# A change to a kernel

A Trainium2 kernel in Tile for eight cores. Each change is traced through the code before it is run; then its result is given, and at the end why.

## The inputs

From the reference program:

~~~python
kernel_name = 'mk_macaron_d1_jaxref_r4_3ccc56'
~~~

The reference program's inputs, by name, type and shape, before any split over the cores:

~~~text
L0_attn_x: bfloat16 [8, 512, 256]
L0_attn_wq_w: bfloat16 [256, 256]
L0_attn_wk_w: bfloat16 [256, 256]
L0_attn_wv_w: bfloat16 [256, 256]
L0_attn_q_norm_w: bfloat16 [256]
L0_attn_k_norm_w: bfloat16 [256]
L0_attn_alpha_w: bfloat16 [1, 16384]
L0_attn_theta_w: bfloat16 [1, 16384]
L0_attn_eta_w: bfloat16 [1, 16384]
L0_attn_mem_w0: bfloat16 [512, 256]
L0_attn_mem_w1: bfloat16 [256, 512]
L0_attn_mem_ln_w: bfloat16 [256]
L0_ffn_router_w: bfloat16 [256, 8]
L0_ffn_router_b: bfloat16 [8]
L0_ffn_sw1: bfloat16 [256, 512]
L0_ffn_sb1: bfloat16 [512]
L0_ffn_sw2: bfloat16 [512, 256]
L0_ffn_sb2: bfloat16 [256]
L0_ffn_rw1: bfloat16 [8, 256, 512]
L0_ffn_rb1: bfloat16 [8, 512]
L0_ffn_rw2: bfloat16 [8, 512, 256]
L0_ffn_rb2: bfloat16 [8, 256]
~~~

## The kernel

This version passes the check below. Parts that the changes do not touch are left out, as marked.

~~~python
from concourse import mybir
from concourse.masks import make_identity
BF = mybir.dt.bfloat16
F32 = mybir.dt.float32
I32 = mybir.dt.int32
ALU = mybir.AluOpType
ACT = mybir.ActivationFunctionType
AX = mybir.AxisListType.X
G8 = [list(range(8))]
AXES = ("core_a", "core_b", "hbm")
NCH = 8
NKA, NEA, NFILL = 8, 5, 5
MAGIC = 1585592812.0 + 30000.0
RP, RQ, RC = 3.335, 5.0016, 0.375
def input_shard_spec():
    return {
        "L0_attn_x": (AXES, None, None),
        "L0_attn_mem_w0": (AXES, None),
        "L0_attn_mem_w1": (None, AXES),
    }
def kernel(tc, ins, outs):
    nc = tc.nc
    out = outs[0]
    I = lambda n: ins["L0_" + n][:]
    V, S, P, T = nc.vector, nc.scalar, nc.gpsimd, nc.tensor
    with nc.allow_low_precision(reason="per-partition partial sums rounded once to bf16"), tc.sbuf_pool(name="const", bufs=1) as cp, tc.sbuf_pool(name="wk", bufs=1) as wk, \
            tc.sbuf_pool(name="wk2", bufs=2) as wk2, tc.sbuf_pool(name="sm", bufs=2) as sm, \
            tc.psum_pool(name="ps", bufs=1) as pp:
        UPT = ["hps", "ysum"]
        def ct(shape, dt, name):
            return cp.tile(shape, dt, name=name)
        X0 = ct([128, 4, 256], BF, "X0")
        nc.sync.dma_start(out=X0[:], in_=I("attn_x")[0].rearrange("(j p) d -> p j d", p=128))
        warm = ct([128, 1], F32, "warm")
        V.memset(warm[:], 0.0)
# ... lines 36 to 38 left out
        rbr = ct([1, 8], BF, "rbr")
        nc.sync.dma_start(out=rbr[:], in_=I("ffn_router_b").unsqueeze(0))
        b1raw = ct([36, 128], BF, "b1raw")
        b2 = ct([9, 256], BF, "b2")
        nc.sync.dma_start(out=b1raw[0:32], in_=I("ffn_rb1").rearrange("e (m p) -> (e m) p", p=128))
        nc.sync.dma_start(out=b1raw[32:36], in_=I("ffn_sb1").rearrange("(m p) -> m p", p=128))
        nc.sync.dma_start(out=b2[0:8], in_=I("ffn_rb2"))
        nc.sync.dma_start(out=b2[8:9], in_=I("ffn_sb2").unsqueeze(0))
        w1 = [ct([128, 2, 512], BF, f"w1_{e}") for e in range(9)]
        w2 = [ct([128, 4, 256], BF, f"w2_{e}") for e in range(9)]
        wraw = {nm: ct([128, 2, 256], BF, f"w{nm}raw") for nm in ("q", "k", "v")}
        m0raw = ct([64, 256], BF, "m0raw")
        m1raw = ct([128, 2, 64], BF, "m1raw")
        aw = ct([128, 3, 256], BF, "aw")
        nraw = ct([1, 2, 256], BF, "nraw")
        lnraw = ct([2, 128], BF, "lnraw")
        def load_w(nm):
            nc.sync.dma_start(out=wraw[nm][:], in_=I(f"attn_w{nm}_w").rearrange("(k p) h -> p k h", p=128))
        for e in range(9):
            s1 = I("ffn_rw1")[e] if e < 8 else I("ffn_sw1")
# ... lines 59 to 64 left out
            if e == 6:
                nc.sync.dma_start(out=nraw[:, 0, :], in_=I("attn_q_norm_w").unsqueeze(0))
                nc.sync.dma_start(out=nraw[:, 1, :], in_=I("attn_k_norm_w").unsqueeze(0))
                nc.sync.dma_start(out=lnraw[:], in_=I("attn_mem_ln_w").rearrange("(k p) -> k p", p=128))
                nc.sync.dma_start(out=m0raw[:], in_=I("attn_mem_w0"))
                nc.sync.dma_start(out=m1raw[:], in_=I("attn_mem_w1").rearrange("(k p) h -> p k h", p=128))
        for i, nm in enumerate(("alpha", "eta", "theta")):
            for h in range(2):
                nc.sync.dma_start(out=aw[64 * h:64 * h + 64, i, :], in_=I(f"attn_{nm}_w")[0].rearrange("(n d) -> n d", d=256))
        load_w("q")
        ident = ct([128, 128], BF, "ident")
# ... lines 76 to 92 left out
        def rsq(dst, src, scale, eps, n):
            tmp = sm.tile([128, n], F32, name=f"rsq{n}")
            V.tensor_scalar(out=tmp[:], in0=src, scalar1=scale, scalar2=eps, op0=ALU.mult, op1=ALU.add)
            P.tensor_tensor(out=dst, in0=tmp[:], in1=mhalf[:].broadcast_to((128, n)), op=ALU.pow)
        class Cyc:
            def __init__(self, tags):
                self.tags, self.i = tags, 0
            def __call__(self, shape, dt, name):
                self.i += 1
                return pp.tile(shape, dt, name=name, tag=self.tags[self.i % len(self.tags)])
        pro_up, pro_dn = Cyc(["bu0", "bu1", "hps"]), Cyc(["ysum"])
        k0_ps, k1_ps = Cyc(["misc"]), Cyc(["yp0"])
        def tp(dst, src, k, m, q=pro_dn):
            t_ = q([128, 512], BF, "tpp")
            T.transpose(t_[0:m, 0:k], src, ident[0:k, 0:k])
            V.tensor_copy(dst, t_[0:m, 0:k])
        b1 = ct([128, 36], F32, "b1")
        wT = {nm: ct([128, 2, 256], BF, f"w{nm}T") for nm in ("q", "k", "v")}
        lnM = ct([128, 2], F32, "lnM0")
        nbc = ct([128, 2, 256], F32, "nbc")
        Wb = wk2.tile([128, 512], BF, name="Wb")
        M = wk2.tile([128, 512], F32, name="M")
        def prep_w(nm):
            for a in range(2):
                t_ = pro_dn([128, 256], BF, "tpp")
                for b in range(2):
                    T.transpose(t_[:, 128 * b:128 * b + 128], wraw[nm][:, b, 128 * a:128 * a + 128], ident[:])
                V.tensor_copy(wT[nm][:, a, :], t_[:])
        def prep_misc():
            tp(lnM[:], lnraw[:], 2, 128)
            nps = pro_dn([128, 512], F32, "nps")
            T.matmul(nps[:], lhsT=ones1[:], rhs=nraw[:].rearrange("o a d -> o (a d)"), start=True, stop=True)
            V.tensor_copy(nbc[:].rearrange("p a d -> p (a d)"), nps[:])
        def prep_mem():
            for k in range(2):
                tp(Wb[:, 64 * k:64 * k + 64], m0raw[:, 128 * k:128 * k + 128], 64, 128)
                dupw = sm.tile([128, 2, 64], BF, name="dupw")
                P.tensor_copy(dupw[:], m1raw[:, k, :].unsqueeze(1).broadcast_to((128, 2, 64)))
                tp(Wb[:, 256 + 128 * k:384 + 128 * k], dupw[:].rearrange("p a b -> p (a b)"), 128, 128)
            P.tensor_copy(Wb[:, 128:256], m1raw[:].rearrange("p a b -> p (a b)"))
            P.tensor_copy(M[:], Wb[:])
        xTs = ct([128, 4, 2, 128], BF, "xTs")
        wE = [ct([128, 9], F32, f"wE{j}") for j in range(4)]
        def ln_a(X):
            st = sm.tile([128, 6], F32, name="st")
            V.bn_stats(out=st[:], in_=X)
            mv = sm.tile([128, 2], F32, name="mv")
            V.bn_aggr(out=mv[:], in_=st[:])
            rstd = sm.tile([128, 1], F32, name="rstd")
            rsq(rstd[:], mv[:, 1:2], 1.0, 1e-5, 1)
            return mv, rstd
        def ln_b(X, mv, rstd):
            nmr = sm.tile([128, 1], F32, name="nmr")
            V.scalar_tensor_tensor(out=nmr[:], in0=mv[:, 0:1], scalar=-1.0, in1=rstd[:], op0=ALU.mult, op1=ALU.mult)
            hi = sm.tile([128, 256], BF, name="hi")
            V.tensor_scalar(out=hi[:], in0=X, scalar1=rstd[:], scalar2=nmr[:], op0=ALU.mult, op1=ALU.add)
            return nmr, hi
        def pre(j, X, acc, up, dn, tail=False, fast=False):
# ... lines 151 to 153 left out
            xf = wk.tile([128, 256], F32, name="xf")
            lo = wk.tile([128, 256], BF, name="lo")
# ... lines 156 to 170 left out
            xl = wk.tile([128, 2, 128], BF, name="xl")
# ... lines 172 to 176 left out
            for k in range(2):
                T.matmul(lgp[:], lhsT=xl[:, k, :], rhs=rw[:, k, :], start=False, stop=False)
            T.matmul(lgp[:], lhsT=ones1[:], rhs=rbr[:], start=False, stop=True)
            yield
            lg = sm.tile([128, 8], F32, name="lg")
            V.tensor_copy(lg[:], lgp[:])
            mx = sm.tile([128, 8], F32, name="mx")
            V.max(out=mx[:], in_=lg[:])
            d = sm.tile([128, 8], F32, name="d")
            V.tensor_scalar(out=d[:], in0=lg[:], scalar1=mx[:, 0:1], scalar2=None, op0=ALU.subtract)
            yield
            th = sm.tile([128, 8], F32, name="th")
            S.activation(th[:], d[:], ACT.Tanh, scale=0.5)
            yield
            den = sm.tile([128, 8], F32, name="den")
            V.tensor_scalar(out=den[:], in0=th[:], scalar1=-1.0, scalar2=1.0, op0=ALU.mult, op1=ALU.add)
            V.reciprocal(den[:], den[:])
            ex = sm.tile([128, 8], F32, name="ex")
            V.scalar_tensor_tensor(out=ex[:], in0=th[:], scalar=1.0, in1=den[:], op0=ALU.add, op1=ALU.mult)
            sme = sm.tile([128, 1], F32, name="sme")
            V.reduce_sum(out=sme[:], in_=ex[:], axis=AX)
# ... lines 198 to 202 left out
            wb = sm.tile([128, 9], BF, name="wb")
# ... lines 204 to 207 left out
            wTs = sm.tile([9, 128], BF, name="wTs")
            V.tensor_copy(wTs[:], wTp[0:9, :])
            yield
            bp = dn([128, 256], F32, "bp")
            T.matmul(bp[:], lhsT=wTs[:], rhs=b2[:], start=True, stop=True)
            V.tensor_tensor(out=acc, in0=bp[:], in1=X, op=ALU.add)
            yield
        def up_u(j, e, up, tag):
            u_ = up([128, 4, 128], F32, "up")
            for m in range(4):
                for k in range(2):
                    T.matmul(u_[:, m, :], lhsT=w1[e][:, k, 128 * m:128 * m + 128], rhs=xTs[:, j, k, :], start=(k == 0), stop=(k == 1))
            h1 = wk2.tile([128, 4, 128], BF, name="h1", tag=tag)
            for m in range(4):
                S.activation(h1[:, m, :], u_[:, m, :], ACT.Gelu, bias=b1[:, 4 * e + m:4 * e + m + 1])
            return h1
        def dn_u(e, h1, dn):
            d_ = dn([128, 256], F32, "dn")
            for m in range(4):
                T.matmul(d_[:], lhsT=h1[:, m, :], rhs=w2[e][:, m, :], start=(m == 0), stop=(m == 3))
            return d_
        def acc_u(j, e, d_, acc, fin):
            V.scalar_tensor_tensor(out=(fin if e == 8 else acc), in0=d_[:], scalar=wE[j][:, e:e + 1], in1=acc, op0=ALU.mult, op1=ALU.add)
        def experts(j, acc, fin, up, dn, tag="h1"):
            h1 = up_u(j, 0, up, tag)
            for e in range(9):
                yield "P"
                hn = up_u(j, e + 1, up, tag) if e < 8 else None
                d_ = dn_u(e, h1, dn)
                h1 = hn
                yield "D"
                acc_u(j, e, d_, acc, fin)
        def run(g):
            for _ in g:
                pass
        nrm_all = [ct([128, 8, 2], BF, f"nrm{t}") for t in range(NCH)]
        dln_all = [ct([128, 8, 2], F32, f"dln{t}") for t in range(NCH)]
        kk_all = [ct([128, 2048], BF, f"kka{t}") for t in range(NCH)]
        kT_all = [t_[:, 0:1024].rearrange("p (k R n) -> p k R n", k=2, R=8) for t_ in kk_all]
        ktm_all = [t_[:, 1024:2048].rearrange("p (b d) -> p b d", b=4) for t_ in kk_all]
        yr = [ct([128, 8, 128], BF, f"yr{t}") for t in range(2)]
        dyT_all = [ct([128, 2, 8, 64], BF, f"dyTa{t}") for t in range(2)]
# ... lines 250 to 253 left out
        fX = [kk_all[j][:].rearrange("p (R d) -> p R d", R=8) for j in range(4)]
        shared = [t_[:] for t_ in nrm_all + dln_all + kk_all + yr + dyT_all + dytm_all + sc_all + [fW0, fW1]]
        X1 = ct([128, 4, 256], F32, "X1")
        ktm = ct([128, 4, 256], BF, "ktm")
        kTo = ct([128, 8, 2, 64], BF, "kTo")
        VK = ct([128, 8, 2, 64], F32, "VK")
# ... lines 260 to 265 left out
        with tc.collective(replica_groups=G8, shared_outs=shared, sems=70) as cc:
            semi = [0]
            def bc(dst, src, acq, **kw):
                s_ = cc.sems[semi[0]]
                semi[0] += 1
                n = cc.remote_dma_broadcast_einops(dst, src, remote_sem=s_, **kw)
                cc.wait_inc(s_, n, acquire=[acq])
            def rms_a(nm, j, dn):
                ps = dn([128, 256], F32, "pj")
                for k in range(2):
                    T.matmul(ps[:], lhsT=xn2Ts[:, j, k, :], rhs=wT[nm][:, k, :], start=(k == 0), stop=(k == 1))
                th = wk.tile([128, 256], F32, name="pth")
                S.activation(th[:], ps[:], ACT.Tanh, scale=0.5)
                return ps, th
            def rms_b(ps, th):
                u = sm.tile([128, 256], F32, name="pu_")
                V.scalar_tensor_tensor(out=u[:], in0=th[:], scalar=1.0, in1=ps[:], op0=ALU.add, op1=ALU.mult)
                return u
            def rms_c(u):
                ms = sm.tile([128, 1], F32, name="ms")
                jk = wk.tile([128, 256], BF, name="junk")
                S.activation(jk[:], u[:], ACT.Square, accum_out=ms[:])
                return ms
            def rms_d(ms):
                r = sm.tile([128, 1], F32, name="pr")
                rsq(r[:], ms[:], 1.0 / 256, 4e-6, 1)
                return r
            def rms_e(widx, r, u, dst):
                V.scalar_tensor_tensor(out=dst, in0=u[:], scalar=r[:], in1=nbc[:, widx, :], op0=ALU.mult, op1=ALU.mult)
            def kv_block(j, up, dn):
                X = X1[:, j, :]
# ... lines 297 to 305 left out
                dots = sm.tile([128, 3], BF, name="dots")
                for i in range(3):
                    junk = sm.tile([128, 256], BF, name="junk2")
                    V.scalar_tensor_tensor(out=junk[:], in0=hi[:], scalar=1.0, in1=aw[:, i, :], op0=ALU.mult, op1=ALU.mult, accum_out=dots[:, i:i + 1])
                yield "P"
                ps, th = rms_a("k", j, dn)
                yield "XD"
                u = rms_b(ps, th)
                yield "P"
                ms = rms_c(u)
                kps = up([128, 512], F32, "kps")
                dps = kps[:, 256:262].rearrange("p (a b) -> p a b", b=3)
                for h in range(2):
                    T.matmul(dps[:, h, :], lhsT=hm[:, h, :], rhs=dots[:], start=True, stop=True)
                ps = kps[:, 0:256].rearrange("p (a b) -> p a b", b=128)
                for k in range(2):
                    for kk in range(2):
                        T.matmul(ps[:, k, :], lhsT=wT["v"][:, kk, 128 * k:128 * k + 128], rhs=xn2Ts[:, j, kk, :], start=(kk == 0), stop=(kk == 1))
                th = wk.tile([128, 2, 128], F32, name="vth")
                S.activation(th[:], ps, ACT.Tanh, scale=0.5)
                yield "XD"
                r = rms_d(ms)
                sc = sm.tile([128, 2, 3], F32, name="sc")
                V.tensor_copy(sc[:], dps)
                scs = sm.tile([128, 2, 2], F32, name="scs")
                V.tensor_copy(scs[:], sc[:, :, 0:2])
                bc(sc_all[j][:], scs[:].rearrange("p h i -> p (h i)"), sc_all[j][:], repeat="R p f -> S p R f")
                vv = wk.tile([128, 2, 128], F32, name="vv")
                V.scalar_tensor_tensor(out=vv[:], in0=th[:], scalar=1.0, in1=ps, op0=ALU.add, op1=ALU.mult)
                yield "XD"
                rms_e(1, r, u, ktm[:, j, :])
                for h in range(2):
                    t = 2 * j + h
                    bc(ktm_all[t], ktm[64 * h:64 * h + 64, j, :], ktm_all[t], repeat="R (a b) f -> S (R a) b f", sizes=dict(b=4))
                yield "P"
                t_ = up([128, 2, 128], BF, "tpk")
                for k in range(2):
                    T.transpose(t_[:, k, :], ktm[:, j, 128 * k:128 * k + 128], ident[:])
                S.copy(kTo[:, 2 * j:2 * j + 2].rearrange("p c k n -> p k c n"), t_[:].rearrange("p k (c n) -> p k c n", n=64))
                yield "XD"
                for h in range(2):
                    t = 2 * j + h
                    bc(kT_all[t], kTo[:, t], kT_all[t], repeat="R p k f -> S p k R f")
                for k in range(2):
                    V.scalar_tensor_tensor(out=VK[:, 2 * j:2 * j + 2, k, :], in0=vv[:, k, :].rearrange("p (c n) -> p c n", n=64), scalar=0.5, in1=kTo[:, 2 * j:2 * j + 2, k, :], op0=ALU.mult, op1=ALU.subtract)
                done[f"k{j}T"] = True
                yield 'XD'
                be = sm.tile([128, 4], F32, name="be")
                V.reduce_sum(out=be[:], in_=sc_all[j][:].rearrange("p R c -> p c R"), axis=AX)
                yield "P"
                tht = sm.tile([128, 4], F32, name="tht")
                S.activation(tht[:], be[:], ACT.Tanh, scale=0.5 / 8)
                tht2 = sm.tile([128, 2], F32, name="tht2")
# ... lines 359 to 365 left out
            def q_block(j, up, dn):
                ps, th = rms_a("q", j, dn)
                yield "XD"
                u = rms_b(ps, th)
                yield "P"
                ms = rms_c(u)
                yield "XD"
                r = rms_d(ms)
                yield "XD"
                rms_e(0, r, u, qtm[:, j, :])
                qb = sm.tile([128, 256], BF, name="qb")
                V.tensor_copy(qb[:], qtm[:, j, :])
                yield "P"
                t_ = up([128, 2, 128], BF, "tpq")
                for k in range(2):
                    T.transpose(t_[:, k, :], qb[:, 128 * k:128 * k + 128], ident[:])
                S.copy(qT[:, j], t_[:])
                yield "XD"
                V.tensor_tensor(out=qtm[:, j, :], in0=qtm[:, j, :], in1=X1[:, j, :], op=ALU.add)
            done, cur = {}, [0]
            class Thread:
                def __init__(self, items):
                    self.items, self.g, self.kind, self.win = list(items), None, None, -1
                def pick(self):
                    if self.g is None:
                        for it in self.items:
                            if it[3] is None or done.get(it[3]):
                                self.items.remove(it)
                                self.name, self.g, self.kind, _ = it
                                return
                def ready(self, cls=None):
                    self.pick()
                    if self.g is None or ("X" in self.kind and self.win == cur[0]):
                        return False
                    return cls is None or cls in self.kind
                def step(self):
                    self.win = cur[0]
                    try:
                        self.kind = next(self.g)
                    except StopIteration:
                        done[self.name] = True
                        self.g = None
            def window():
                cur[0] += 1
            def pump(th_, cls=None, n=1):
                for _ in range(n):
                    if not th_.ready(cls):
                        return
                    th_.step()
            def finish(name, *ths):
                while not done.get(name):
                    window()
                    for th_ in ths:
                        if not done.get(name):
                            pump(th_)
            bg_up, bg_dn, bg_k = Cyc(["bu0"]), Cyc(["bd"]), Cyc(["bu1"])
            def blk(j):
                return X1[:, j, :]
            p_ps = Cyc(["misc", "yp0"])
            tp(b1[:], b1raw[:], 36, 128)
            for j in range(4):
                run(pre(j, X0[:, j, :], blk(j), p_ps, p_ps))
            run(experts(0, blk(0), blk(0), Cyc(["hps", "bu1"]), Cyc(["yp1"]), "h1"))
            prep_w("k")
            prep_w("v")
            prep_misc()
            prep_mem()
            prep_w("q")
            K0 = kv_block(0, k0_ps, k0_ps)
            for _ in range(NKA):
                next(K0)
            E1 = experts(1, blk(1), blk(1), bg_up, bg_dn, "h1b")
            for _ in range(1 + 2 * NEA):
                next(E1)
            man = tc.manual_schedule()
            man.__enter__()
            Et = Thread([("f1", E1, "P", None), ("f2", experts(2, blk(2), blk(2), bg_up, bg_dn, "h1b"), "P", "f1"), ("f3", experts(3, blk(3), blk(3), bg_up, bg_dn, "h1b"), "P", "f2")])
            kv = [kv_block(j, bg_k, bg_k) for j in range(4)]
            qb = [q_block(j, bg_k, bg_k) for j in range(4)]
            Kt = Thread([("k1", kv[1], "D", "f1"), ("k2", kv[2], "D", "f2"), ("k3", kv[3], "D", "f3"), ("q0", qb[0], "P", "f1"), ("q1", qb[1], "P", "k1"), ("q2", qb[2], "P", "k2"), ("q3", qb[3], "P", "k3")])
            while not done.get("k0T"):
                next(K0)
                pump(Et)
            for _ in range(NFILL):
                window()
                pump(Et, "D")
                pump(Et, "P")
                pump(Kt)
            run(K0)
            epsr = ct([2, 64], BF, "epsr")
            ones2b = ct([2, 128], BF, "ones2b")
            V.memset(ones2b[:], 1.0)
            eh = 1e-6
            import struct
            bits = struct.unpack("<I", struct.pack("<f", eh))[0]
# ... lines 461 to 463 left out
            E = None
            Sx = lnS = None
            clip = None
            HAs = hps = None
            def b2_(a):
                return a.unsqueeze(1).broadcast_to((128, 2, 64))
            def st64(n):
                return wk.tile([128, 64], F32, name=n)
            hot = [None]
            def heat(n):
                if done.get("f3"):
                    if hot[0] is None:
                        hot[0] = pp.tile([128, 512], F32, name="hot", tag="bu0")
                    for _ in range(n):
                        T.matmul(hot[0][:], lhsT=ident[:], rhs=w1[0][:, 0, :], start=True, stop=True)
            for t in range(NCH):
                be_ = beta[:, t:t + 1]
# ... lines 481 to 484 left out
                if t == 0:
                    hps = pp.tile([128, 512], F32, name="hps", tag="hps")
                    for h in range(2):
                        for k in range(2):
                            T.matmul(hps[64 * h:64 * h + 64, 0:256], lhsT=Wb[:, 64 * k:64 * k + 64], rhs=kTt[:, k, 4 * h:4 * h + 4, :].rearrange("p b n -> p (b n)"), start=(k == 0), stop=(k == 1))
                    Hc = hps[:, 0:256]
                else:
                    Hs = wk2.tile([128, 256], F32, name="Hs")
                    Hc = Hs[:]
                tT = wk2.tile([128, 256], F32, name="tT")
                uT = wk2.tile([128, 256], BF, name="uT")
                ysend = wk2.tile([128, 8, 2, 64], BF, name="ysend")
                hv = [slice(0, 128), slice(128, 256)]
                if t > 0:
                    clip = sm.tile([128, 1], F32, name="clip")
                    V.reciprocal(clip[:], tot[:])
                for c in hv:
                    if t > 0:
                        V.scalar_tensor_tensor(out=Hs[:, c], in0=hgp[:, c], scalar=clip[:], in1=HAs[:, c], op0=ALU.mult, op1=ALU.add)
                    S.activation(tT[:, c], Hc[:, c], ACT.Tanh, scale=0.5)
                if t > 0:
                    Wn = wk2.tile([128, 512], BF, name="Wb")
                    V.scalar_tensor_tensor(out=Wn[:, 256:512], in0=gp[:, 256:512], scalar=clip[:], in1=A[:, 256:512], op0=ALU.mult, op1=ALU.add)
                W1T = Wb if t == 0 else Wn
                yps = [pp.tile([128, 2, 256], F32, name=f"yp{h}", tag=f"yp{h}") for h in range(2)]
                for c in hv:
                    V.scalar_tensor_tensor(out=uT[:, c], in0=tT[:, c], scalar=1.0, in1=Hc[:, c], op0=ALU.add, op1=ALU.mult)
                    for h in range(2):
                        for k in range(2):
                            T.matmul(yps[h][:, k, c], lhsT=W1T[64 * h:64 * h + 64, 256 + 128 * k:384 + 128 * k], rhs=uT[64 * h:64 * h + 64, c], start=True, stop=True)
                heat(3)
                if t > 0:
                    cG = wk2.tile([128, 512], F32, name="cG")
# ... lines 518 to 525 left out
                if t > 0:
                    S.activation(cG[:, 128:512], gp[:, 128:512], ACT.Copy, scale=clip[:])
                bc(yr[t % 2][:], ysend[:].rearrange("p b k n -> p b (k n)"), yr[t % 2][:], rearrange="R p S f -> S p R f")
                window()
                pump(Et, "D")
                pump(Et, "P")
                if t in (2, 4, 6):
                    finish("k%d" % (t // 2), Kt, Et)
                if t > 0:
                    V.tensor_tensor(out=Wn[:, 0:128], in0=A[:, 0:128], in1=cG[:, 0:128], op=ALU.add)
                    lnN = sm.tile([128, 2], F32, name="lnN")
                    V.scalar_tensor_tensor(out=lnN[:], in0=red[:], scalar=clip[:], in1=lnA[:], op0=ALU.mult, op1=ALU.add)
                    lnSn = sm.tile([128, 2], F32, name="lnSn")
                    if E is None:
                        V.tensor_scalar(out=lnSn[:], in0=red[:], scalar1=clip[:], scalar2=None, op0=ALU.mult)
                    else:
                        V.scalar_tensor_tensor(out=lnSn[:], in0=red[:], scalar=clip[:], in1=lnE[:], op0=ALU.mult, op1=ALU.add)
                    lnS, Wb, lnM = lnSn, Wn, lnN
                hps2 = pp.tile([128, 512], F32, name="hps2", tag="hps")
                Hp = hps2[:, 0:256]
                kv = kTt.rearrange("p k R (a b) -> p k b (R a)", b=4)
                for b in range(4):
                    for k in range(2):
                        T.matmul(hps2[:, 64 * b:64 * b + 64], lhsT=kv[:, k, b], rhs=Wb[:, 64 * k:64 * k + 64], start=(k == 0), stop=(k == 1))
                sps = pp.tile([128, 512], F32, name="sps", tag="misc")
                sps3 = pp.tile([128, 512], F32, name="sps3", tag="yp1")
                S1, S2, S3 = sps[:, 0:64], sps3[:, 64:128], sps3[:, 0:64]
                T.matmul(S1, lhsT=ones2b[:], rhs=epsr[:], start=True, stop=False)
                t2 = wk2.tile([128, 256], F32, name="t2")
                S.activation(t2[:], Hp, ACT.Tanh, scale=0.5)
                Hsb = wk2.tile([128, 256], F32, name="Hsb")
                S.copy(Hsb[:], Hp)
                cln = sm.tile([128, 2], F32, name="cln")
                V.tensor_scalar(out=cln[:], in0=lnM[:], scalar1=ct_, scalar2=None, op0=ALU.mult)
                L2 = sm.tile([128, 2], F32, name="L2")
                V.tensor_tensor(out=L2[:], in0=cln[:], in1=lnM[:], op=ALU.mult)
                ncln = sm.tile([128, 2], F32, name="ncln")
                V.tensor_scalar(out=ncln[:], in0=cln[:], scalar1=-1.0, scalar2=None, op0=ALU.mult)
                LA = wk.tile([128, 2, 64], F32, name="LA")
                L2b = wk.tile([128, 2, 128], BF, name="L2b")
                cVK = wk.tile([128, 2, 64], F32, name="cVK")
# ... lines 567 to 569 left out
                if t > 0:
                    Mn = wk2.tile([128, 512], F32, name="M")
# ... lines 572 to 574 left out
                    else:
                        Sn = wk2.tile([128, 512], F32, name="Sn")
# ... lines 577 to 579 left out
                window()
                pump(Et, 'D')
                sg = wk2.tile([128, 256], F32, name="sg")
                V.tensor_scalar(out=sg[:], in0=t2[:], scalar1=0.5, scalar2=0.5, op0=ALU.mult, op1=ALU.add)
                htm = wk2.tile([128, 4, 2, 64], BF, name="htm")
# ... lines 585 to 587 left out
                window()
                pump(Kt, "D")
                ysum = pp.tile([128, 512], F32, name="ysum", tag="ysum")
                for r_ in range(8):
                    T.matmul(ysum[:, 0:128], lhsT=ident[:], rhs=yr[t % 2][:, r_, :], start=(r_ == 0), stop=(r_ == 7))
                yv = ysum[:, 0:128].rearrange("p (k n) -> p k n", k=2)
                y2 = wk.tile([128, 2, 64], BF, name="y2")
                S.activation(y2[:], yv, ACT.Square)
                lay = wk.tile([128, 2, 64], BF, name="lay")
                V.tensor_tensor(out=lay[:], in0=LA[:], in1=yv, op=ALU.mult)
                T.matmul(S1, lhsT=onesD[:], rhs=y2[:, 0, :], start=False, stop=False)
                T.matmul(S1, lhsT=onesD[:], rhs=y2[:, 1, :], start=False, stop=True)
                for k in range(2):
                    T.matmul(S2, lhsT=L2b[:, k, :], rhs=y2[:, k, :], start=(k == 0), stop=(k == 1))
                for k in range(2):
                    T.matmul(S3, lhsT=onesD[:], rhs=lay[:, k, :], start=(k == 0), stop=(k == 1))
                L2y = wk.tile([128, 2, 64], F32, name="L2y")
# ... lines 605 to 607 left out
                window()
                pump(Et, "P")
                pump(Kt, "P")
                heat(7)
                z0, q1, q2, q3, r = map(st64, ("z0", "q1", "q2", "q3", "r"))
                p_, r2, q_, r3, t_ = map(st64, ("p_", "r2", "q_", "r3", "t_"))
                u1 = wk.tile([128, 2, 64], F32, name="u1")
                u2 = wk.tile([128, 2, 64], F32, name="u2")
# ... lines 616 to 618 left out
                V.scalar_tensor_tensor(out=q3[:], in0=q2[:], scalar=RP, in1=q2[:], op0=ALU.add, op1=ALU.mult)
                V.scalar_tensor_tensor(out=r[:], in0=q3[:], scalar=RQ, in1=z0[:], op0=ALU.add, op1=ALU.mult)
                V.tensor_tensor(out=r2[:], in0=r[:], in1=r[:], op=ALU.mult)
                V.tensor_tensor(out=p_[:], in0=r[:], in1=S2, op=ALU.mult)
                P.tensor_tensor(out=u2[:], in0=LA[:], in1=b2_(r[:]), op=ALU.mult)
                V.tensor_tensor(out=r3[:], in0=r2[:], in1=r[:], op=ALU.mult)
                V.tensor_tensor(out=q_[:], in0=p_[:], in1=S3, op=ALU.subtract)
                V.tensor_tensor(out=u1[:], in0=L2y[:], in1=b2_(r2[:]), op=ALU.mult)
                V.tensor_tensor(out=t_[:], in0=q_[:], in1=r3[:], op=ALU.mult)
                V.tensor_tensor(out=u1[:], in0=u2[:], in1=u1[:], op=ALU.subtract)
                v_ = wk.tile([128, 2, 64], F32, name="v_")
                V.tensor_tensor(out=v_[:], in0=b2_(t_[:]), in1=yv, op=ALU.mult)
                dyT = wk.tile([128, 2, 64], BF, name="dyT")
                V.tensor_tensor(out=dyT[:], in0=v_[:], in1=u1[:], op=ALU.add)
                dva, dma = dyT_all[t % 2], dytm_all[t % 2]
                bc(dva[:], dyT[:], dva[:], repeat="R p k f -> S p k R f")
                tpd = pp.tile([128, 512], BF, name="tpd", tag="misc")
                for k in range(2):
                    T.transpose(tpd[0:64, 128 * k:128 * k + 128], dyT[:, k, :], ident[:])
                dytm = wk.tile([64, 256], BF, name="dytm")
                S.copy(dytm[:], tpd[0:64, 0:256])
                bc(dma[:], dytm[:], dma[:], repeat="R (a b) f -> S (R a) b f", sizes=dict(b=4))
                a_ = wk2.tile([128, 4, 64], F32, name="a_")
                V.scalar_tensor_tensor(out=a_[:], in0=sgv, scalar=1.0, in1=htm[:, :, 0, :], op0=ALU.subtract, op1=ALU.mult)
                ds = wk2.tile([128, 4, 64], F32, name="ds")
                P.tensor_tensor(out=ds[:], in0=sgv, in1=a_[:], op=ALU.subtract)
                P.tensor_copy(htm[:, :, 1, :], htm[:, :, 0, :])
                window()
                pump(Et, "D")
                pump(Et, "P")
                pump(Kt, None, 2)
                heat(2)
                yh = wk.tile([128, 2, 64], F32, name="yh")
                V.tensor_tensor(out=yh[:], in0=b2_(r[:]), in1=yv, op=ALU.mult)
                dsend = sm.tile([128, 2], F32, name="dsend")
                e1 = wk.tile([128, 2, 64], F32, name="e1")
                for k in range(2):
                    V.scalar_tensor_tensor(out=e1[:, k, :], in0=yh[:, k, :], scalar=ncln[:, k:k + 1], in1=cVK[:, k, :], op0=ALU.mult, op1=ALU.add)
                for k in range(2):
                    e2 = wk.tile([128, 64], F32, name="e2")
                    V.scalar_tensor_tensor(out=e2[:], in0=e1[:, k, :], scalar=1.0, in1=yh[:, k, :], op0=ALU.mult, op1=ALU.mult, accum_out=dsend[:, k:k + 1])
                bc(dln_all[t][:], dsend[:], dln_all[t][:], repeat="R p f -> S p R f")
                if t > 0:
                    E = wk.tile([128, 512], F32, name="E")
                    S.activation(E[:], Sx[:], ACT.Copy, scale=et_)
                dhp = pp.tile([128, 2, 256], F32, name="dhp", tag="yp0")
                dh = dhp[:, 0, :].rearrange("p (b n) -> p b n", n=64)
                dv = dva[:].rearrange("p k R (a b) -> p k b (R a)", b=4)
                for b in range(4):
                    for k in range(2):
                        T.matmul(dh[:, b, :], lhsT=dv[:, k, b], rhs=Wb[:, 128 + 64 * k:192 + 64 * k], start=(k == 0), stop=(k == 1))
                dH = wk2.tile([128, 4, 64], BF, name="dH")
                V.tensor_tensor(out=dH[:], in0=dh, in1=ds[:], op=ALU.mult)
                gp = pp.tile([128, 512], F32, name="gp", tag="ysum")
                nsend = sm.tile([128, 2], BF, name="nsend")
                g0 = pp.tile([128, 512], F32, name="g0", tag="misc")
                tps = g0[:, 128:145]
                jk = wk2.tile([128, 256], BF, name="gjunk")
# ... lines 677 to 685 left out
                red = sm.tile([128, 2], F32, name="red")
                V.reduce_sum(out=red[:], in_=dln_all[t][:].rearrange("p R c -> p c R"), axis=AX)
                dq = sm.tile([128, 1], BF, name="dq")
                dqj = sm.tile([128, 2], F32, name="dqj")
                V.scalar_tensor_tensor(out=dqj[:], in0=red[:], scalar=1.0, in1=red[:], op0=ALU.mult, op1=ALU.mult, accum_out=dq[:])
                A = wk2.tile([128, 512], F32, name="A")
# ... lines 692 to 695 left out
                heat(1)
                if not last:
                    Gb = wk2.tile([128, 128], BF, name="Gb")
                    S.copy(Gb[:], g0[:, 0:128])
                T.matmul(tps[:, 16:17], lhsT=onesb[:], rhs=dq[:], start=True, stop=True)
                if not last:
                    if t in (1, 3, 5):
                        finish("k%dT" % (t // 2 + 1), Kt, Et)
                    kTn = kT_all[t + 1]
                    hps = pp.tile([128, 512], F32, name="hps", tag="hps")
                    def hmm(src, dst):
                        for h in range(2):
                            for k in range(2):
                                T.matmul(dst[64 * h:64 * h + 64, :], lhsT=src[:, 64 * k:64 * k + 64], rhs=kTn[:, k, 4 * h:4 * h + 4, :].rearrange("p b n -> p (b n)"), start=(k == 0), stop=(k == 1))
                if not last:
                    Ab = wk2.tile([128, 128], BF, name="Ab")
                    V.tensor_copy(Ab[:], A[:, 0:128])
                    hmm(Ab, hps[:, 0:256])
                    HAs = wk2.tile([128, 256], F32, name="HAs")
                    S.copy(HAs[:], hps[:, 0:256])
                T.matmul(tps[:, 0:16], lhsT=onesb[:], rhs=nrm_all[t][:].rearrange("p R c -> p (R c)"), start=True, stop=True)
                if not last:
                    hgp = pp.tile([128, 256], F32, name="hgp", tag="yp1")
# ... lines 719 to 721 left out
                lnA = sm.tile([128, 2], F32, name="lnA")
                if t == 0:
                    E = lnE = None
                    V.tensor_scalar(out=lnA[:], in0=lnM[:], scalar1=be_, scalar2=None, op0=ALU.mult)
                else:
                    lnE = sm.tile([128, 2], F32, name="lnE")
                    V.tensor_scalar(out=lnE[:], in0=lnS[:], scalar1=et_, scalar2=None, op0=ALU.mult)
                    V.scalar_tensor_tensor(out=lnA[:], in0=lnM[:], scalar=be_, in1=lnE[:], op0=ALU.mult, op1=ALU.add)
                window()
                pump(Et, "D")
                pump(Et, "P")
                pump(Kt, None, 2)
                heat(4)
                tot = sm.tile([128, 1], F32, name="tot")
# ... lines 736 to 738 left out
            Wn = wk2.tile([128, 512], BF, name="Wb")
            clip = sm.tile([128, 1], F32, name="clip")
# ... lines 741 to 743 left out
            lnN = sm.tile([128, 2], F32, name="lnN")
            V.scalar_tensor_tensor(out=lnN[:], in0=red[:], scalar=clip[:], in1=lnA[:], op0=ALU.mult, op1=ALU.add)
            Wb, lnM = Wn, lnN
            bc(fW0[:], Wb[:, 0:128].rearrange("p (k n) -> p k n", k=2), fW0[:], repeat="R p k f -> S p k R f")
            bc(fW1[:], Wb[0:64, 256:512], fW1[:], repeat="R (a b) f -> S (R a) b f", sizes=dict(b=4))
            for n_ in range(4):
                finish("q%d" % n_, Kt, Et)
            man.__exit__(None, None, None)
            w0v = fW0[:].rearrange("p k R (a b) -> p k b (R a)", b=4)
            t_up, t_dn = Cyc(["bu0", "bu1"]), Cyc(["bd", "yp1"])
            r_all = Cyc(["misc", "ysum", "hps", "yp0"])
            X2 = qtm
            def read(j, r_ps):
# ... lines 757 to 760 left out
                th = wk2.tile([128, 4, 128], F32, name="qth")
                S.activation(th[:], hp[:], ACT.Tanh, scale=0.5)
                yield
                uq = wk2.tile([128, 4, 128], BF, name="uq")
                V.scalar_tensor_tensor(out=uq[:], in0=th[:], scalar=1.0, in1=hp[:], op0=ALU.add, op1=ALU.mult)
                yq = r_ps([128, 256], F32, "yq")
                for b in range(4):
                    T.matmul(yq[:], lhsT=uq[:, b, :], rhs=fW1[:, b, :], start=(b == 0), stop=(b == 3))
                yield
                jk = wk.tile([128, 256], BF, name="junk")
                ms = sm.tile([128, 1], F32, name="ms")
# ... lines 772 to 779 left out
                yield
                yield from pre(j, X2[:, j, :], blk(j), r_ps, r_ps, j == 0, j == 0)
            rd = [read(j, r_all) for j in range(4)]
            next(rd[0])
            lnd = wk.tile([128, 2, 128], F32, name="lnd")
            lnp = pp.tile([128, 512], F32, name="lnp", tag="misc")
# ... lines 786 to 788 left out
            lnb = wk.tile([128, 256], F32, name="lnb")
# ... lines 790 to 792 left out
            for j in range(4):
                xo = sm.tile([128, 256], BF, name="xo")
# ... lines 795 to 806 left out
~~~

## The check

Each version is built for the chip and then run in the instruction-level simulator with its race detector on. The run must end, and the outputs must be finite and agree with the reference within bounds. A version can fail by a data race, a semaphore race, a deadlock, NaN or inf, wrong values, a read of memory that it has not written, or a refusal by the build. The simulator fills memory that was never written with NaN and refuses most reads of bytes that still belong to an earlier tile. Tile gives a tile its slot at its first write; tiles of one tag take their slots in the order in which the code first writes them, while other ready work may be reordered; a deadlock over slots is found when the kernel is built.

## Change 1, to the kernel above

~~~diff
--- before.py
+++ after.py
@@ -112,25 +112,25 @@
         nbc = ct([128, 2, 256], F32, "nbc")
         Wb = wk2.tile([128, 512], BF, name="Wb")
         M = wk2.tile([128, 512], F32, name="M")
-        def prep_w(nm):
-            for a in range(2):
-                t_ = pro_dn([128, 256], BF, "tpp")
+        def prep_w(nm, a, q):
+            if True:
+                t_ = q([128, 256], BF, "tpp")
                 for b in range(2):
                     T.transpose(t_[:, 128 * b:128 * b + 128], wraw[nm][:, b, 128 * a:128 * a + 128], ident[:])
                 V.tensor_copy(wT[nm][:, a, :], t_[:])
-        def prep_misc():
-            tp(lnM[:], lnraw[:], 2, 128)
-            nps = pro_dn([128, 512], F32, "nps")
+        def prep_misc(q):
+            tp(lnM[:], lnraw[:], 2, 128, q)
+            nps = q([128, 512], F32, "nps")
             T.matmul(nps[:], lhsT=ones1[:], rhs=nraw[:].rearrange("o a d -> o (a d)"), start=True, stop=True)
             V.tensor_copy(nbc[:].rearrange("p a d -> p (a d)"), nps[:])
-        def prep_mem():
-            for k in range(2):
-                tp(Wb[:, 64 * k:64 * k + 64], m0raw[:, 128 * k:128 * k + 128], 64, 128)
-                dupw = sm.tile([128, 2, 64], BF, name="dupw")
-                P.tensor_copy(dupw[:], m1raw[:, k, :].unsqueeze(1).broadcast_to((128, 2, 64)))
-                tp(Wb[:, 256 + 128 * k:384 + 128 * k], dupw[:].rearrange("p a b -> p (a b)"), 128, 128)
-            P.tensor_copy(Wb[:, 128:256], m1raw[:].rearrange("p a b -> p (a b)"))
-            P.tensor_copy(M[:], Wb[:])
+        def prep_mem(k, q):
+            tp(Wb[:, 64 * k:64 * k + 64], m0raw[:, 128 * k:128 * k + 128], 64, 128, q)
+            dupw = sm.tile([128, 2, 64], BF, name="dupw")
+            P.tensor_copy(dupw[:], m1raw[:, k, :].unsqueeze(1).broadcast_to((128, 2, 64)))
+            tp(Wb[:, 256 + 128 * k:384 + 128 * k], dupw[:].rearrange("p a b -> p (a b)"), 128, 128, q)
+            if k == 1:
+                P.tensor_copy(Wb[:, 128:256], m1raw[:].rearrange("p a b -> p (a b)"))
+                P.tensor_copy(M[:], Wb[:])
         xTs = ct([128, 4, 2, 128], BF, "xTs")
         wE = [ct([128, 9], F32, f"wE{j}") for j in range(4)]
         def ln_a(X):
@@ -334,9 +334,10 @@
                 V.scalar_tensor_tensor(out=vv[:], in0=th[:], scalar=1.0, in1=ps, op0=ALU.add, op1=ALU.mult)
                 yield "XD"
                 rms_e(1, r, u, ktm[:, j, :])
-                for h in range(2):
+                def send_tm(h):
                     t = 2 * j + h
                     bc(ktm_all[t], ktm[64 * h:64 * h + 64, j, :], ktm_all[t], repeat="R (a b) f -> S (R a) b f", sizes=dict(b=4))
+                send_tm(0)
                 yield "P"
                 t_ = up([128, 2, 128], BF, "tpk")
                 for k in range(2):
@@ -346,6 +347,7 @@
                 for h in range(2):
                     t = 2 * j + h
                     bc(kT_all[t], kTo[:, t], kT_all[t], repeat="R p k f -> S p k R f")
+                send_tm(1)
                 for k in range(2):
                     V.scalar_tensor_tensor(out=VK[:, 2 * j:2 * j + 2, k, :], in0=vv[:, k, :].rearrange("p (c n) -> p c n", n=64), scalar=0.5, in1=kTo[:, 2 * j:2 * j + 2, k, :], op0=ALU.mult, op1=ALU.subtract)
                 done[f"k{j}T"] = True
@@ -423,35 +425,62 @@
                 return X1[:, j, :]
             p_ps = Cyc(["misc", "yp0"])
             tp(b1[:], b1raw[:], 36, 128)
-            for j in range(4):
+            for j in range(2):
                 run(pre(j, X0[:, j, :], blk(j), p_ps, p_ps))
-            run(experts(0, blk(0), blk(0), Cyc(["hps", "bu1"]), Cyc(["yp1"]), "h1"))
-            prep_w("k")
-            prep_w("v")
-            prep_misc()
-            prep_mem()
-            prep_w("q")
-            K0 = kv_block(0, k0_ps, k0_ps)
-            for _ in range(NKA):
-                next(K0)
-            E1 = experts(1, blk(1), blk(1), bg_up, bg_dn, "h1b")
-            for _ in range(1 + 2 * NEA):
-                next(E1)
             man = tc.manual_schedule()
             man.__enter__()
-            Et = Thread([("f1", E1, "P", None), ("f2", experts(2, blk(2), blk(2), bg_up, bg_dn, "h1b"), "P", "f1"), ("f3", experts(3, blk(3), blk(3), bg_up, bg_dn, "h1b"), "P", "f2")])
-            kv = [kv_block(j, bg_k, bg_k) for j in range(4)]
+            def more():
+                for j in (2, 3):
+                    q_ = Cyc(["misc"])
+                    yield from pre(j, X0[:, j, :], blk(j), q_, q_)
+                q_ = Cyc(["misc"])
+                for nm in "kv":
+                    for a in range(2):
+                        prep_w(nm, a, q_)
+                        yield
+                prep_misc(q_)
+                yield
+                prep_mem(0, q_)
+                yield
+                prep_mem(1, q_)
+                yield
+                for a in range(2):
+                    prep_w("q", a, q_)
+                    yield
+            Mt = more()
+            def pm(n=1):
+                for _ in range(n):
+                    next(Mt, None)
+            Ea = Thread([("f0", experts(0, blk(0), blk(0), Cyc(["bu0"]), Cyc(["bd"]), "h1"), "P", None)])
+            Eb = Thread([("f1", experts(1, blk(1), blk(1), Cyc(["bu1"]), Cyc(["yp1"]), "h1b"), "P", None)])
+            Ec = Thread([("f2", experts(2, blk(2), blk(2), Cyc(["hps"]), Cyc(["ysum"]), "h1"), "P", None)])
+            pump(Ea)
+            pump(Eb)
+            for e in range(9):
+                pump(Ea)
+                pm()
+                pump(Ea)
+                pm(e >= 5)
+                pump(Eb)
+                pm()
+                pump(Eb)
+            kv = [kv_block(0, Cyc(["bu0"]), Cyc(["bu0"])), kv_block(1, Cyc(["bu1"]), Cyc(["bu1"])), kv_block(2, bg_k, bg_k), kv_block(3, bg_k, bg_k)]
             qb = [q_block(j, bg_k, bg_k) for j in range(4)]
-            Kt = Thread([("k1", kv[1], "D", "f1"), ("k2", kv[2], "D", "f2"), ("k3", kv[3], "D", "f3"), ("q0", qb[0], "P", "f1"), ("q1", qb[1], "P", "k1"), ("q2", qb[2], "P", "k2"), ("q3", qb[3], "P", "k3")])
-            while not done.get("k0T"):
-                next(K0)
-                pump(Et)
-            for _ in range(NFILL):
+            K0, K1 = Thread([("k0", kv[0], "D", None)]), Thread([("k1", kv[1], "D", None)])
+            Et = Thread([("f3", experts(3, blk(3), blk(3), bg_up, bg_dn, "h1b"), "P", None)])
+            Kt = Thread([("k2", kv[2], "D", None), ("k3", kv[3], "D", "f3"), ("q0", qb[0], "P", None), ("q1", qb[1], "P", None), ("q2", qb[2], "P", "k2"), ("q3", qb[3], "P", "k3")])
+            while not (done.get("k0T") and done.get("k1T")):
                 window()
-                pump(Et, "D")
-                pump(Et, "P")
-                pump(Kt)
-            run(K0)
+                if not done.get("k0T"):
+                    pump(K0)
+                pump(Ec)
+                if not done.get("k1T"):
+                    pump(K1)
+                pm(1)
+            pm(20)
+            while not done.get("f2"):
+                pump(Ec)
+            finish("k0", K0)
             epsr = ct([2, 64], BF, "epsr")
             ones2b = ct([2, 128], BF, "ones2b")
             V.memset(ones2b[:], 1.0)
@@ -529,7 +558,9 @@
                 window()
                 pump(Et, "D")
                 pump(Et, "P")
-                if t in (2, 4, 6):
+                if t == 1:
+                    finish("k1", K1)
+                if t in (4, 6):
                     finish("k%d" % (t // 2), Kt, Et)
                 if t > 0:
                     V.tensor_tensor(out=Wn[:, 0:128], in0=A[:, 0:128], in1=cG[:, 0:128], op=ALU.add)
@@ -699,7 +730,7 @@
                     S.copy(Gb[:], g0[:, 0:128])
                 T.matmul(tps[:, 16:17], lhsT=onesb[:], rhs=dq[:], start=True, stop=True)
                 if not last:
-                    if t in (1, 3, 5):
+                    if t in (3, 5):
                         finish("k%dT" % (t // 2 + 1), Kt, Et)
                     kTn = kT_all[t + 1]
                     hps = pp.tile([128, 512], F32, name="hps", tag="hps")
~~~

### Trace

1. Hunks, in order.
 - `prep_w`, `prep_misc` and `prep_mem` now take a PSUM allocator `q`, and `prep_w` and `prep_mem` also an index, so that they can run in pieces. They touch `wT`, `lnM`, `nbc`, `Wb`, `M` and `dupw`.
 - `kv_block`: the second `ktm_all` broadcast becomes `send_tm(1)`, issued after the two `kT_all` broadcasts. This changes the order of `cc.sems` indices.
 - Prologue: `pre(2)`, `pre(3)` and the prep pieces become generator `Mt` on tag `misc`. `manual_schedule` is entered earlier.
 - Experts 0, 1 and 2 run on tags bu0/bd, bu1/yp1 and hps/ysum. `K0` and `K1` run side by side on bu0 and bu1.
 - Main loop: `finish("k1", K1)` at t=1; k2 and k3 finish at 4 and 6; the k1T finish at t=1 goes.

2. Expert threads. Can `Ea` or `Eb` be left unfinished before its tag is reused? `experts` gives "P" on the first step, then two steps per expert: 1 + 18 = 19, the last ending in StopIteration. `pump(Ea)` runs 1 + 9·2 = 19 times, and `Eb` likewise, so f0 and f1 are done when the loop ends. `Ea` and `Ec` share SBUF tag `h1`, but `Ec` first steps after f0. Tags bu0 and bu1 pass to `K0` and `K1` after that. No overlap.

3. PSUM tags of the new phase. The eight tags are hps, ysum, misc, yp0, yp1, bu0, bu1 and bd. Each `up` tile is 4·128·4 = 2048 bytes, one bank. `d_` is read by `acc_u` before the next `dn_u` writes that tag. The `up` tile is read by its four Gelu activations before the next `up_u`. In one `kv_block` with a single tag, `pj` is read in `rms_b` before `kps` is written, and `kps` is read by `sc` and `vv` before `tpk`. Each thread alone is sound on its tag.

4. `Mt` on the single tag `misc`. `pre` formerly alternated misc and yp0. Would it hold two PSUM tiles at once? The printed end goes `lgp` → `lg`, `wTp` → `wTs`, then `bp`, each read before the next write. The transposes before `lgp` are partly left out, so nothing is concluded there.

5. Prep before use. The `pm` calls of the e loop step `Mt` 9·2 + 4 = 22 times. With Y yields per `pre`, `wT["k"]` is complete at step 2Y+2, and the while loop adds one step per window. Y and the number of `K0` steps before `rms_a("k")` lie partly in left-out lines. Ten yields per `pre` would put `wT["k"]` at exactly 22. This stays open, without evidence of a fault.

6. `send_tm(1)`. Does the later broadcast read a `ktm` row that was rewritten? `ktm[:, j, :]` is written once per j, by `rms_e`. The semaphore is taken when the call is traced, each one is used once, and the number of broadcasts is unchanged. All cores trace the same order. This closes.

7. `K0` beside `K1`. Each window of the while loop does `pump(K0)`, `pump(Ec)`, `pump(K1)`, `pm(1)`. Both generators start in the first window and advance one step per window. An "X" kind blocks only a second step in one window. They therefore stay in lockstep, `K0` one pump ahead.

8. Which tiles does `kv_block` keep across a yield, and in how many slots? The `sm` ones (among them `pu_`, `ms`, `pr` and `dots`) have two slots, enough for two threads. The `wk` ones have one: `tc.sbuf_pool(name="wk", bufs=1)`. These are `pth`, `vth` and `vv`. The diff leaves that pool alone, and both generators use the same names, hence the same tags.

9. `pth` by hand. In window w, `K0` writes it with `S.activation(th[:], ps[:], ACT.Tanh, scale=0.5)` and yields. `K1` then writes its own `pth` in window w. `K0`'s reader, `V.scalar_tensor_tensor(out=u[:], in0=th[:] ...)`, is written in w+1. The second tile needs the slot whose release depends on an instruction that comes later in the code. Here the waiting writer is ScalarE and the reader is VectorE, so per-engine order alone would not necessarily close a cycle.

10. `vv` by hand. In window v, `K0` runs `vv = wk.tile(...)` and `V.scalar_tensor_tensor(out=vv[:], ...)`, then yields "XD". In v+1 it runs `rms_e` and `send_tm(0)`. In v+2 it makes `tpk` and `kTo`. In v+3 it reads `vv` in `V.scalar_tensor_tensor(out=VK[...], in0=vv[:, k, :]...)`.
 - `K1` writes its `vv` in window v, three windows before that read.
 - Slot count: one, held by `K0`'s `vv` until both `VK` instructions are done.
 - Both the waiting write and the releasing read are VectorE instructions. The Trainium skill states that the VectorE queue is strict FIFO.
 - In code order on VectorE: `K0 vv`, `K1 vv` (needs the slot), `K0 rms_e`, `K0 VK` (frees the slot). `K1 vv` waits for an instruction behind itself.

11. Could reordering save it? With free scheduling, `K0`'s `rms_e`, `kTo` and `VK` do not depend on `K1`, so `K1`'s `vv` could be put off. However, `man = tc.manual_schedule()` and `man.__enter__()` now stand before the whole phase, and `man.__exit__` comes after the time loop. The name, and the hand-interleaved pumps, say that code order is kept there. Under that order the slot cycle is certain.

12. Did the old code have this overlap? It drove `K0` with no other `kv_block` or `q_block` beside it until `done["k0T"]`, which is set just after the `VK` lines. Its other `kv_block` and `q_block` items ran in sequence inside the one thread `Kt`. Thus two `vv` tiles were never live together; the lockstep is new.

13. Remaining places. `finish("k1", K1)` at t=1 precedes the `beta` columns used from t=2. k1T is done before the loop, so dropping its finish is harmless. `Kt` starts k2 after f2, and k3 waits for f3. These close.

14. Weighing. The one-slot `vv` tag shared by two threads in lockstep is a cycle on VectorE under the manual order; `pth` and `vth` overlap in the same way. The open count of step 5 is only possible. Slots are assigned at build, so the expected first failure is a slot deadlock found there. The residual doubt is how strictly the manual schedule holds the order.

Verdict before the run: it deadlocks (chance of passing: 14 in 100).

### Result

The version deadlocked.

~~~text
concourse.bass_interp.DeadlockException: Deadlock detected!
Tile vv_1113 (needed by I-1114, InstTensorScalarPtr from kernel.py::334) is waiting for a slot of tag 'vv' (without tag= or offset=, a tile's tag is its name) of pool 'wk' (bufs=1); all of that tag's slots are held by vv_1082.
If the tiles on a line above must be live at the same time, raise bufs= for their tag or give some of them another tag.
Core 0, ins I-1115, InstTensorScalarPtr from kernel.py::294 deadlocked waiting for instruction I-1114, InstTensorScalarPtr from kernel.py::334 to start in instruction I-1115
Core 0, ins I-1116, InstRemoteDMABroadcastHostgenTriggerAnt from kernel.py::271 deadlocked waiting for instruction I-1115, InstTensorScalarPtr from kernel.py::294 to complete in instruction I-1116
Core 0, ins I-1117, InstRemoteWaitInc from kernel.py::272 deadlocked waiting for instruction I-1116, InstRemoteDMABroadcastHostgenTriggerAnt from kernel.py::271 to complete in instruction I-1117
Core 0, ins I-1118, InstTensorScalarPtr from kernel.py::230 deadlocked waiting for instruction I-1115, InstTensorScalarPtr from kernel.py::294 to start in instruction I-1118
Core 0, ins I-1119, InstTensorScalarPtr from kernel.py::294 deadlocked waiting for instruction I-1118, InstTensorScalarPtr from kernel.py::230 to start in instruction I-1119
Core 0, ins I-1120, InstRemoteDMABroadcastHostgenTriggerAnt from kernel.py::271 deadlocked waiting for instruction I-1119, InstTensorScalarPtr from kernel.py::294 to complete in instruction I-1120
Core 0, ins I-1120, InstRemoteDMABroadcastHostgenTriggerAnt from kernel.py::271 deadlocked waiting for instruction I-1117, InstRemoteWaitInc from kernel.py::272 to start in instruction I-1120
Core 0, ins I-1121, InstRemoteWaitInc from kernel.py::272 deadlocked waiting for instruction I-1120, InstRemoteDMABroadcastHostgenTriggerAnt from kernel.py::271 to complete in instruction I-1121
[cut]
~~~

## Trying a fix

Steps 8 and 10 found this fault. `vv_1113`, needed by I-1114 at line 334, is `K1`'s tile; `vv_1082` is `K0`'s and fills the one slot of tag `vv` in `wk`. I-1115 at line 294, a `rms_e`, and I-1118 at line 230, an `acc_u`, queue behind it. The value needs a home per block: its own columns of `VK`.

~~~diff
--- before.py
+++ after.py
@@ -331,6 +331,6 @@
                 V.tensor_copy(scs[:], sc[:, :, 0:2])
                 bc(sc_all[j][:], scs[:].rearrange("p h i -> p (h i)"), sc_all[j][:], repeat="R p f -> S p R f")
-                vv = wk.tile([128, 2, 128], F32, name="vv")
-                V.scalar_tensor_tensor(out=vv[:], in0=th[:], scalar=1.0, in1=ps, op0=ALU.add, op1=ALU.mult)
+                for k in range(2):
+                    V.scalar_tensor_tensor(out=VK[:, 2 * j:2 * j + 2, k, :], in0=th[:, k, :].rearrange("p (c n) -> p c n", n=64), scalar=1.0, in1=ps[:, k, :].rearrange("p (c n) -> p c n", n=64), op0=ALU.add, op1=ALU.mult)
                 yield "XD"
                 rms_e(1, r, u, ktm[:, j, :])
@@ -350,5 +350,5 @@
                 send_tm(1)
                 for k in range(2):
-                    V.scalar_tensor_tensor(out=VK[:, 2 * j:2 * j + 2, k, :], in0=vv[:, k, :].rearrange("p (c n) -> p c n", n=64), scalar=0.5, in1=kTo[:, 2 * j:2 * j + 2, k, :], op0=ALU.mult, op1=ALU.subtract)
+                    V.scalar_tensor_tensor(out=VK[:, 2 * j:2 * j + 2, k, :], in0=VK[:, 2 * j:2 * j + 2, k, :], scalar=0.5, in1=kTo[:, 2 * j:2 * j + 2, k, :], op0=ALU.mult, op1=ALU.subtract)
                 done[f"k{j}T"] = True
                 yield 'XD'
~~~

Each block now keeps the fp32 product in its own `VK` columns and scales it in place, so tag `vv` and its cycle are gone, with 1 KiB per partition less in `wk`. `pth` and `vth` keep one slot: their writers are on ScalarE, their readers on VectorE, and both threads' writes precede I-1114 in the code without being reported. The main risk is a later fault that the deadlock hid, in the threads beside the time loop or in left-out lines. Chance of passing: 70 in 100.

The patched version passed the check.

The run confirms that the build ends without tag `vv` and that the check passes; the patched version was not run on a chip. The patch cures the fault and keeps the lockstep of `K0` and `K1`. It gives up one whole-tile VectorE write for two halves and writes `VK` earlier. `pth` and `vth` still have one slot for both threads, which passed here. The value did not strictly need a home per block: by the code, two slots for `vv` would also part the two live tiles.

## Why change 1 failed

Under a kept code order, when a tile lives across a yield and its tag has one slot, the write of a second instance stepped in that span must wait for the read that frees the first. If that write stands before that read on one in-order engine, as with `vv` on VectorE, it waits for ever. Before the change one slot was enough: no other block ran beside `K0` until `k0T`, and the other blocks followed one another inside `Kt`.

On a chip. The build stops while the instructions are being ordered, so no program exists and nothing reaches a chip.

The trace in hindsight. The forecast was right, and step 10 decided it. The message, as cut, prints the start of the cycle but not the `VK` reads. Step 9 rightly left `pth` open on engine order. Step 14 went too far in saying that `pth` and `vth` overlap "in the same way": their lifetimes do overlap, but their waiting writers are on ScalarE and the reads that free them on VectorE. The patched version leaves both in `wk` and passed. Step 11 read the effect of `manual_schedule` from its name; the printed wait of I-1115 for I-1114 "to start" agrees with it. Steps 4 and 5 rested on left-out lines; the patched version leaves those parts as they were, which settles the doubts for the check.

To carry over. When a change interleaves two instances of a generator under a kept code order, list every tile that lives across a yield and compare its tag's slots with the number of tiles of that tag live at once. Where the slots are fewer, check whether the read that frees a slot is held, by engine order or through other instructions, behind the write that waits for it.
